# A change to a kernel

A Trainium2 kernel in raw Bass. Each change is traced through the code before it is run; then its result is given, and at the end why.

## The inputs

From the reference program:

~~~python
kernel_name = 'mk_cond_seq_d2_seqx_r8_58cd03'
~~~

The reference program's inputs, by name, type and shape:

~~~text
x: float32 [2, 512, 128]
cond_1024: float32 [2, 128]
L0_cond_ln1_g: float32 [128]
L0_cond_ln1_b: float32 [128]
L0_cond_ln2_g: float32 [128]
L0_cond_ln2_b: float32 [128]
L0_cond_ada_w: float32 [128, 768]
L0_cond_ada_b: float32 [768]
L0_cond_grid_wq: float32 [128, 128]
L0_cond_grid_wk: float32 [128, 128]
L0_cond_grid_wv: float32 [128, 128]
L0_cond_grid_wo: float32 [128, 128]
L0_cond_reg_wq: float32 [128, 128]
L0_cond_reg_wk: float32 [128, 128]
L0_cond_reg_wv: float32 [128, 128]
L0_cond_reg_wo: float32 [128, 128]
L0_cond_ent_wq: float32 [128, 128]
L0_cond_ent_wk: float32 [128, 128]
L0_cond_ent_wv: float32 [128, 128]
L0_cond_ent_wo: float32 [128, 128]
L0_cond_sem_wq: float32 [128, 128]
L0_cond_sem_wk: float32 [128, 128]
L0_cond_sem_wv: float32 [128, 128]
L0_cond_sem_wo: float32 [128, 128]
L0_cond_fus_wg: float32 [512, 4]
L0_cond_fus_bg: float32 [4]
L0_cond_fus_wo: float32 [128, 128]
L0_cond_ffn_w1: float32 [128, 512]
L0_cond_ffn_w2: float32 [512, 128]
L0_cond_ffn_w3: float32 [128, 512]
L1_cond_norm_g: float32 [128]
L1_cond_norm_b: float32 [128]
L1_cond_Wq: float32 [128, 128]
L1_cond_bq: float32 [128]
L1_cond_Wk: float32 [128, 128]
L1_cond_bk: float32 [128]
L1_cond_Wv: float32 [128, 128]
L1_cond_bv: float32 [128]
L1_cond_emb_W: float32 [128, 256]
L1_cond_emb_b: float32 [256]
L1_cond_sn_g: float32 [128]
L1_cond_sn_b: float32 [128]
L1_cond_out_W: float32 [128, 128]
L1_cond_out_b: float32 [128]
~~~

## The kernel

This version passes the check below. Parts that the changes do not touch are left out, as marked.

~~~python
from contextlib import ExitStack
import concourse.bass as bass
from concourse import mybir
F32 = mybir.dt.float32
BF16 = mybir.dt.bfloat16
ALU = mybir.AluOpType
ACT = mybir.ActivationFunctionType
AX = mybir.AxisListType
P = 128
B, S, D = 2, 512, 128
T = B * S
NT = T // P
QT = S // P
H, DH = 16, 8
G = 4
NG = H // G
F = 512
FT = F // P
# ... lines 19 to 41 stand in the diff
            return ctx.enter_context(nc.sbuf_tensor(name, shape, dt))
        def sem(name):
            return ctx.enter_context(nc.semaphore(name))
        qk_dram = [[nc.dram_tensor(f"qk_{t}{s}", [B * NG, G, DH, TERMS, S], BF16).ap() for s in "kq"] for t in "gs"]
        x_sb = sb("x_sb", [P, NT, D])
        pa = sb("pa", [P, A_END])
# ... lines 48 to 55 stand in the diff
        vb = sb("vb", [P, 4, QT, G, VW])
        prod = sb("prod", [P, 5 * NT * D])
        parts_mem = sb("parts", [P, 4, 3, B, S], BF16)
        kv = sb("kv", [P, 5, 2, NT, D])
        ql = sb("ql", [P, 2, NT, D])
        o_sb = sb("o_sb", [P, 2, QT, B * NG + 1, G * DH])
# ... lines 62 to 68 stand in the diff
        bst = sb("bst", [P, NT, 6])
        rstd = sb("rstd", [P, 4, NT])
# ... lines 71 to 77 left out
        ls = sb("ls", [P, 5 * NT * H])
        lsm = sb("lsm", [P, 2, NT * H])
        wop = sb("wop", [P, B, 4, D + 4])
        a_buf = parts_mem[:, :, :, :, :].rearrange("p a b c d -> p (a b c d)")[:, 0:8192].bitcast(F32) \
# ... lines 82 to 85 left out
        pv = prod[:, :].rearrange("p (n t d) -> p n t d", n=5, t=NT)
        o_loc = pv[:, 1:4:2]
        woT_sb = oev[:, :].rearrange("p (i c) -> p i c", i=4)
# ... lines 89 to 95 stand in the diff
        th = kvf[:, 4096:5120].rearrange("p (n s) -> p n s", n=2)
        hv = kvf[:, 5120:6144].rearrange("p (n s) -> p n s", n=2)
# ... lines 98 to 116 left out
        OUT_BANKS = ((0, 1, 7), (2, 3, 4), (0, 1, 6), (0, 1, 7))
        OW = D + 4
        LAST = ((0, 1, 7), (2, 3, 4))
        ps = ctx.enter_context(nc.psum_tensor("ps", [P, 8, 512], F32))
        def bank(i):
            return ps[:, i, :]
        names = """warm_in warmed x0_in x1_in pa_in wqk_in wb_in wo_in wc_in rw_in cst_in grid0_out sem0_out
# ... lines 124 to 129 left out
          var3 rstd3 xh3_ready xT3 nx3 qv_mm k_mm q_max qv_ready q_exp k_max k_exp kt_mm kt_sb ctx_mm ctx_sb qT qT_sb
          yl_mm var4 rstd4 xh4_ready xT4 h4 h4_tanh u4 z_mm o_ready gb_ready""".split()
# ... lines 132 to 138 stand in the diff
                count[0] += 1
                ins.then_inc(s, 1)
                eng.wait_ge(s, count[0])
# ... lines 142 to 145 left out
        def _(sp):
            xs = x.rearrange("b (t p) d -> b p t d", p=P)
            sp.dma_start(x_sb[:, 0:QT, :], xs[0]).then_inc(sm["x0_in"], 16)
            sp.dma_start(pa[:, :], pk_a).then_inc(sm["pa_in"], 16)
            sp.dma_start(x_sb[:, QT:NT, :], xs[1]).then_inc(sm["x1_in"], 16)
            sp.dma_start(wb[:, 0:512], pk_b[:, 0:512]).then_inc(sm["wqk_in"], 16)
# ... lines 152 to 159 stand in the diff
            def parts_out(i):
                b, n = i // 4, i % 4
                ty, side = n // 2, n % 2
                dst = qk_dram[ty][side].rearrange("(b g) h d j q -> b (g h d) j q", b=B)[b]
                runs = ((5, 1, 0), (3, 2, 0), (0, 3, 0)) if side else ((0, 3, 0), (3, 2, 1), (5, 1, 2))
                for k, (j0, c, first) in enumerate(runs):
                    sp.wait_ge(sm[f"part{k + 1}"], i + 1)
                    src = parts_mem[:, n, first:first + (c if side else 1), b, :]
                    sp.dma_start(dst[:, j0:j0 + c, :], src if side else src.broadcast_to([P, c, S])) \
# ... lines 169 to 183 stand in the diff
                    far = P - 1 - edge
                    end = (NT - 1) * (edge > 0)
                    for dst, src in ((kv[to:to + BULK, slot], kv[at:at + BULK, 1]),
                                     (kv[to + BULK:to + P - 1, slot], kv[at + BULK:at + P - 1, 1]),
                                     (kv[edge:edge + 1, slot, :, tile_to:tile_to + NT - 1],
                                      kv[far:far + 1, 1, :, tile_at:tile_at + NT - 1]),
                                     (kv[edge:edge + 1, slot, :, end], kv[edge:edge + 1, 1, :, end])):
# ... lines 191 to 197 stand in the diff
            sp.wait_ge(qk_out[1][0], OUTS)
            load(1, 0)
            for i in range(4, 8):
# ... lines 201 to 221 stand in the diff
                sp.dma_start(dst[:, pair], x_sb[:, 2 * pair:2 * pair + 2, :]).then_inc(sm["out_done"], 16)
            sp.wait_ge(sm["out_done"], 16 * (NT // 2))
        @block.gpsimd
        def _(gp):
            link = chainer(gp, sm["gp_chain"])
            link(gp.memset(mhalf[:, :], -0.5))
            def inv_std(k, eps, t0, t1, var, ready):
                gp.wait_ge(*var)
                link(gp.tensor_scalar(rstd[:, k, t0:t1], mv[:, k, t0:t1, 1], eps, None, ALU.add))
                gp.tensor_tensor(rstd[:, k, t0:t1], rstd[:, k, t0:t1], mhalf[:, t0:t1], ALU.pow).then_inc(ready, 1)
            for b in range(B):
                inv_std(0, 1e-6, QT * b, QT * (b + 1), (sm["var1"], b + 1), sm["rstd1"])
            gp.memset(vb[:, :, :, :, :], 1.0).then_inc(sm["ones_set"], 1)
            gp.wait_ge(sm["nx_ready"], 2)
# ... lines 236 to 249 stand in the diff
                ins = gp.tensor_tensor(pv[:, n], kv[:, n, 0], ql[:, 0 if n < 3 else 1], ALU.mult)
            link(ins)
            pg = prod[:, :].rearrange("p (g d) -> p g d", d=DH)
            link(gp.tensor_tensor(pg[:, :, 0:4], pg[:, :, 0:4], pg[:, :, 4:8], ALU.add))
            link(gp.tensor_tensor(pg[:, :, 0:2], pg[:, :, 0:2], pg[:, :, 2:4], ALU.add))
# ... lines 255 to 284 stand in the diff
            link(gp.tensor_tensor(cgb, cond, rw[:, R_OB:R_OB + P].unsqueeze(1).broadcast_to([P, B, D]), ALU.mult))
            for b in range(B):
                inv_std(1, 1e-6, QT * b, QT * (b + 1), (sm["var2"], b + 1), sm["rstd2"])
            for b in range(B):
                inv_std(2, 1e-5, QT * b, QT * (b + 1), (sm["var3"], b + 1), sm["rstd3"])
                t = slice(QT * b, QT * (b + 1))
                gp.wait_ge(sm["x2_done"], b + 1)
# ... lines 292 to 295 left out
        def max_evac(act, step, par):
            act.wait_ge(sm["mt_ready"], step + 1)
            act.activation(mrow[:, par, :], bank(7)[0:3 * G, 0:S // 2].bitcast(BF16), ACT.Copy).then_inc(sm["mt_evac"], 1)
        @block.scalar
        def _(act):
            link = chainer(act, sm["act_chain"])
            act.sem_inc(sm["st_free"], 2)
# ... lines 303 to 320 left out
            for t in range(NT):
                act.wait_ge(sm["tok_mm"], t + 1)
                bk = bank(2 + t % 4)
# ... lines 324 to 332 left out
            for j in range(NT, 3 * NT):
                act.wait_ge(sm["tok_mm"], j + 1)
                src = bank(2 + j % 4)
                if j < 2 * NT:
                    dst = kv[:, 1:4:2, :, j - NT, :]
                    act.activation(dst, src.rearrange("p (n a d) -> p n a d", n=2, a=2), ACT.Copy).then_inc(sm["tok_act"], 1)
# ... lines 339 to 343 left out
            def o_evac(n):
# ... lines 345 to 377 stand in the diff
                act.activation(nT[:, b, :], bank((5, 0)[b]), ACT.Identity, scale=ga[:, 1, b:b + 1],
# ... lines 379 to 393 left out
            def q_exp(b):
                act.wait_ge(sm["q_max"], b + 1)
                qb = q_sb[:, QT * b:QT * (b + 1), :]
                act.activation(qb, qb, ACT.Exp).then_inc(sm["q_exp"], 1)
# ... lines 398 to 444 left out
        def _(dve):
            link = chainer(dve, sm["dve_chain"])
# ... lines 447 to 475 left out
            dve.tensor_tensor(ba[:, :, :], ba[:, :, :], ada[:, 3:6, :], ALU.add).then_inc(sm["ga_ready"], 1)
# ... lines 477 to 480 left out
            dve.tensor_scalar(gr[:, :, D:2 * D], gr[:, :, D:2 * D], 0.5, None, ALU.mult).then_inc(sm["gr_ready"], 1)
            for i in range(9):
                if i < 8:
# ... lines 484 to 487 left out
                    dve.scalar_tensor_tensor(resid[i % 3], bank(4 + n), SCALE if n % 2 else 1.0, parts_mem[:, n, 0, b, :],
                                             ALU.mult, ALU.subtract).then_inc(sm["resid1"], 1)
                if i >= 1:
                    b, n = (i - 1) // 4, (i - 1) % 4
                    dve.wait_ge(sm["resid1"], i)
# ... lines 493 to 519 stand in the diff
                dve.reciprocal(orec[:, :].unsqueeze(2), t7[:, :, DH:DH + 1]).then_inc(sm["o_rec"], 1)
# ... lines 521 to 527 stand in the diff
                i, n, bk = ((0, 3, 6), (3, 1, 7))[k // 3]
                src = bank(bk)[:, 0:n * (D + 4)].rearrange("p (i c) -> p i c", i=n)
# ... lines 530 to 538 left out
                if k == 5:
                    ins.then_inc(sm["fold_sb"], 1)
                    dve.wait_ge(sm["fold_sb"], 1)
# ... lines 542 to 576 stand in the diff
                dve.wait_ge(sm["p_mm"], 2 * (k + 1))
# ... lines 578 to 586 left out
            def x1_pair(k):
                g = gate[:, k]
                dve.wait_ge(sm["gate_exp"], k + 1)
# ... lines 590 to 592 left out
                for m in range(8):
# ... lines 594 to 597 left out
                    src = bank(OUT_BANKS[k][j])[:, OW * i:OW * i + D] if i < 3 else \
# ... lines 599 to 608 left out
            def xhat(k, b, src, var, inv, ready):
                dve.wait_ge(inv, b + 1)
                dve.wait_ge(var, b + 1)
                for t in range(QT):
                    normalise(k, QT * b + t, xh[:, QT * b + t, :], src[:, t, :]).then_inc(ready, 1)
# ... lines 614 to 619 left out
            def stats2(b):
                dve.wait_ge(sm["x1_step"], 16 * (b + 1))
# ... lines 622 to 634 stand in the diff
                dve.scalar_tensor_tensor(hv[:, n % 2], th[:, n % 2], 1.0, bank(2 + 2 * (n % 2)), ALU.add, ALU.mult) \
# ... lines 636 to 638 left out
                dve.tensor_tensor(u_sb[:, f, b, :], hv[:, n % 2], bank(3 + 2 * (n % 2)), ALU.mult).then_inc(sm["u_ready"], 1)
            def x2(b):
# ... lines 641 to 644 left out
                dve.tensor_tensor(tiles(b), tiles(b), hb, ALU.add).then_inc(sm["x2_done"], 1)
# ... lines 646 to 649 left out
            def k_max(b):
# ... lines 651 to 654 left out
                dve.tensor_tensor(k[:, 2:3], pa[:, C_BK:C_BK + 1], k[:, 1:2], ALU.subtract).then_inc(sm["k_max"], 1)
# ... lines 656 to 748 left out
        def _(pe):
            pe.sem_inc(sm["ot_ready"], 1)
            pe.sem_inc(sm["a_free"], 2)
# ... lines 752 to 778 left out
            def token_product(j, halves=(0, 1)):
                dst = bank(2 + j % 4)
# ... lines 781 to 791 left out
                side, c = (nxb, 512 * (1 + j // NT)) if j < 2 * NT else (nxs, 1280)
# ... lines 793 to 816 left out
            def fold():
                pe.wait_ge(sm["woT_sb"], 1)
                for i in range(4):
                    dst = bank(6 + i // 3)[:, (D + 4) * (i % 3):(D + 4) * (i % 3 + 1)]
                    pe.matmul(dst[:, 0:D], woT_sb[:, i, :], wc[:, W_FWO:W_FWO + D], start=True, stop=True)
# ... lines 822 to 849 stand in the diff
                    ins = pe.matmul(bank(6)[VW * h:VW * (h + 1), q], vb[:, u, kt, h, :],
                                    a_buf[:, kt % 2, h, q], start=kt == 0 and half == 0, stop=kt == QT - 1 and half == 1)
# ... lines 852 to 869 stand in the diff
            pe.wait_ge(sm["gr_ready"], 1)
# ... lines 871 to 877 stand in the diff
                    if step == 0 and r == 7:
# ... lines 879 to 889 stand in the diff
                    pe.wait_ge(sm["loc_out"], 1)
                    pe.wait_ge(sm["s_max"], 16 * STEPS)
                elif t == QT:
                    pe.wait_ge(sm["o_norm"], STEPS + 1)
                elif t not in (1, QT + 1):
                    pe.wait_ge(sm["oT_sb"], t - 1)
                def tile(ty):
                    first = b * NG + 1
                    return o_sb[:, ty, q, first:first + NG, :].rearrange("p g c -> p (g c)")
                srcs = [tile(0), o_loc[:, 0, t, :], o_loc[:, 1, t, :], tile(1)]
                for i, src in enumerate(srcs):
                    ins = pe.transpose(bank((t % 2, 5 + t % 2 * 2)[b])[:, P * i:P * (i + 1)], src, ident)
                ins.then_inc(sm["oT"], 1)
            def out_product(t):
                k, j = t // 2, t % 2
                pe.wait_ge(sm["oT_sb"], (QT, QT, NT, NT)[k])
                if k == 0:
                    pe.wait_ge(sm["o_norm"], STEPS)
                elif k >= 2:
                    pe.wait_ge(sm["x1_step"], 8 if k == 2 else 24)
                    pe.wait_ge(sm["o_evac"], STEPS + 1)
                for i in range(4):
                    bk, c = (OUT_BANKS[k][j], OW * i) if i < 3 else (OUT_BANKS[k][2], OW * j)
# ... lines 913 to 960 stand in the diff
                if n >= 2:
# ... lines 962 to 1017 left out
            def xT2(b):
                pe.wait_ge(sm["oT_sb"], NT)
# ... lines 1020 to 1022 left out
            def xT4(b):
                transposes(LAST[b][0], xh, sm["xT4"], sm["xh4_ready"], QT * b)
            def keep_warm(bk, n):
                for _ in range(n):
                    pe.matmul(bank(bk)[:, 0:2 * P], ident_b, cb[:, :], start=True, stop=True)
            pe.wait_ge(sm["wc_in"], 16)
            for t in range(2, QT):
                out_product(t)
            pe.wait_ge(sm["x1_step"], 8)
            pe.wait_ge(sm["o_evac"], STEPS + 1)
# ... lines 1033 to 1037 left out
            pe.wait_ge(sm["oT_sb"], NT)
# ... lines 1039 to 1087 left out
def _constants():
    import numpy as np
# ... lines 1090 to 1097 stand in the diff
        kside[3 * t + 1] = -s * at
        kside[3 * t + 2] = s
# ... lines 1100 to 1115 stand in the diff
        if t % QT == 0:
# ... lines 1117 to 1124 stand in the diff
    from concourse.bass_utils import run_bass_kernel_spmd as run
# ... lines 1126 to 1132 stand in the diff
    cond = a["cond_1024"]
    cols = np.stack([l0["ln1_g"], l0["ln2_g"], l1["sn_g"], l0["ln1_b"], l0["ln2_b"], l1["sn_b"], l1["norm_g"], l1["norm_b"],
                     l1["bk"], cond[0], cond[1], block(ab, 1), block(ab, 4), block(eb, 0), block(ab, 0), block(ab, 3),
                     block(eb, 1)], 1)
    pk_a = np.concatenate([cols, block(aw, 1), block(aw, 4), block(ew, 0), block(aw, 0), block(aw, 3), block(ew, 1),
                           block(aw, 2), block(aw, 5), eye, hmask, lmask], 1)
    pk_b = np.concatenate([l0["grid_wk"], l0["grid_wq"], l0["sem_wk"], l0["sem_wq"],
# ... lines 1140 to 1142 left out
    w2 = l0["ffn_w2"].reshape(FT, P, D).transpose(1, 0, 2).reshape(P, FT * D)
    pk_c = np.concatenate([l0["grid_wo"], l0["reg_wo"], l0["ent_wo"], l0["sem_wo"], l0["fus_wo"], fwg,
# ... lines 1145 to 1151 stand in the diff
    args.append(nc.dram_tensor("out", (B, S, D), F32, kind="ExternalOutput").ap())
    program(nc, *args)
    r = run(nc, [arrays], core_ids=[0])
    return r.results[0]["out"]
~~~

## The check

Each version is built for the chip and then run in the instruction-level simulator with its race detector on. The run must end, and the outputs must be finite and agree with the reference within bounds. A version can fail by a data race, a semaphore race, a deadlock, NaN or inf, wrong values, a read of memory that it has not written, or a refusal by the build. The simulator fills memory that was never written with NaN and refuses most reads of bytes that still belong to an earlier tile.

## Change 1, to the kernel above

~~~diff
--- before.py
+++ after.py
@@ -19,23 +19,27 @@
 SCALE = 1.0 / DH ** 0.5
 TERMS = 6
 DATA = TERMS * DH
-MROW = 64
+HALF = P // 2
+BIAS = 3 * QT
+MROW = DATA + BIAS
+PARTS = 3
+CROWS = HALF - DATA
 OUTS = 16 * 2 * 3
-LOADS = 16 * (2 + 1)
-ROWS = MROW + 3 * G
+LOADS = 16 * 2 * 2
 STEPS = 2 * B * NG
 VW = 32
 WARM = 20
-LOOPED = STEPS // 4 - 1
 T_AT = (5, 7, 9, 11)
 O_AT = (6, 7)
 BULK = 112
+HEADS = (1, 0, 3, 2)
+LOC_SOFT = 3
 C_GAIN, C_BIAS, C_NG, C_NB, C_BK, C_COND, C_ADA, C_END = 0, 3, 6, 7, 8, 9, 11, 17
 A_W, A_GW, A_ID, A_HM, A_LM, A_END = (C_END + n for n in (0, 768, 1024, 1152, 1280, 1304))
 R_G, R_BQ, R_BV, R_OB, R_COND, R_FB, R_END = 0, 256, 384, 512, 640, 896, 900
 W_WO, W_FWO, W_FWG, W_W1, W_W3, W_W2, W_QV, W_K, W_OUT, W_END = (
     0, 512, 640, 656, 1168, 1680, 2192, 2448, 2576, 2704)
-def program(nc, x, pk_a, pk_b, pk_c, rows, cst_bf, stk_c, stk_o, out):
+def program(nc, x, pk_a, pk_b, pk_c, rows, cst_bf, stk_c, out):
     ctx = ExitStack()
     with ctx:
         def sb(name, shape, dt=F32):
@@ -48,8 +52,8 @@
         wb = sb("wb", [P, 1536])
         wc = sb("wc", [P, W_END])
         rw = sb("rw", [P, R_END])
-        cb = sb("cb", [P, 2 * P], BF16)
-        stk = sb("stk", [ROWS, 4, 2, G, S], BF16)
+        cb = sb("cb", [P, 6 * P], BF16)
+        stk = sb("stk", [P, 4, 2, G // 2, S], BF16)
         nxb = sb("nx", [P, B, S])
         nxs = sb("nxs", [P, B, S])
         vc = sb("vc", [P, 2, B * NG, QT, G * DH])
@@ -62,7 +66,7 @@
         oev = sb("oev", [P, S])
         mneg = sb("mneg", [P, 2, G * QT])
         mres = sb("mres", [P, 2, G * QT])
-        mprt = sb("mprt", [P, 2, QT, 3, G], BF16)
+        mprt = sb("mprt", [P, 2, QT, G, PARTS], BF16)
         mrow = sb("mrow", [G * 3, 2, S], BF16)
         orec = sb("orec", [P, QT * G])
         mv = sb("mv", [P, 4, NT, 2])
@@ -89,7 +93,11 @@
         ident = pa[:, A_ID:A_ID + P]
         hmask = pa[:, A_HM:A_HM + P]
         lmask = pa[:, A_LM:A_LM + 3 * NT]
-        ident_b, diag_b = cb[:, 0:P], cb[:, P:2 * P]
+        ident_b = cb[:, 0:P]
+        def ident_h(half, f):
+            return cb[HALF * half:HALF * (half + 1), P * (2 + f):P * (3 + f)]
+        def diag_h(half, f):
+            return cb[HALF * half:HALF * (half + 1), P * (4 + f):P * (5 + f)]
         oT_sb = kvf[:, 0:2048].rearrange("p (n i c) -> p n i c", n=QT, i=4)
         xh = kvf[:, 2048:3072].rearrange("p (t d) -> p t d", t=NT)
         nT = kvf[:, 3072:4096].rearrange("p (b s) -> p b s", b=B)
@@ -132,7 +140,7 @@
         sm = {n: sem(n) for n in names}
         load_done = [sem(f"load_done{u}") for u in range(4)]
         v_done = [sem(f"v_done{u}") for u in range(4)]
-        m_done = [sem(f"m_done{u}") for u in range(4)]
+        m_done = [[sem(f"m_done{u}_{p}") for p in range(2)] for u in range(4)]
         def chainer(eng, s):
             count = [0]
             def link(ins):
@@ -152,8 +160,8 @@
             sp.dma_start(rw[:, :], rows).then_inc(sm["rw_in"], 16)
             sp.dma_start(wb[:, 512:1536], pk_b[:, 512:1536]).then_inc(sm["wb_in"], 16)
             stk_r = stk[:, :, :, :, :].rearrange("r a b c d -> r (a b c d)")
-            sp.dma_start(stk_r[DATA:MROW, :], stk_c).then_inc(sm["cst_in"], 16)
-            sp.dma_start(stk_r[MROW:ROWS, :], stk_o).then_inc(sm["cst_in"], 16)
+            for half in range(2):
+                sp.dma_start(stk_r[HALF * half + DATA:HALF * (half + 1), :], stk_c).then_inc(sm["cst_in"], 16)
             sp.dma_start(cb[:, :], cst_bf).then_inc(sm["cst_in"], 16)
             sp.dma_start(wc[:, 0:W_W1], pk_c[:, 0:W_W1]).then_inc(sm["wo_in"], 16)
             sp.dma_start(wc[:, W_W1:W_END], pk_c[:, W_W1:W_END]).then_inc(sm["wc_in"], 16)
@@ -169,15 +177,17 @@
                         .then_inc(qk_out[ty][b], 16)
             def load(u, bg):
                 for side in range(2):
-                    src = qk_dram[u % 2][side].rearrange("n h d j q -> n (d j) h q")
-                    sp.dma_start(stk[0:DATA, u, side, :, :], src[bass.ds(bg, 1)].rearrange("o r h q -> (o r) h q")) \
-                        .then_inc(load_done[u], 16)
-                sp.dma_start(stk[MROW:ROWS, u, 1, :, :].rearrange("r h q -> r (h q)"), stk_o[:, G * S:2 * G * S]) \
-                    .then_inc(load_done[u], 16)
-            def max_rows(step, u):
+                    src = qk_dram[u % 2][side].rearrange("n (p s) d j q -> n s (d j) p q", s=2)
+                    for half in range(2):
+                        sp.dma_start(stk[HALF * half:HALF * half + DATA, u, side, :, :], src[bg, half]) \
+                            .then_inc(load_done[u], 16)
+            def max_rows(step):
+                u = step % 4
                 sp.wait_ge(sm["mt_evac"], step + 1)
-                sp.dma_start(stk[MROW:ROWS, u, 1, :, :],
-                             mrow[:, u % 2, :].unsqueeze(1).broadcast_to([3 * G, G, S])).then_inc(m_done[u], 16)
+                for h in HEADS:
+                    at = HALF * (h % 2) + MROW
+                    sp.dma_start(stk[at:at + PARTS, u, 1, h // 2, :],
+                                 mrow[PARTS * h:PARTS * (h + 1), u % 2, :]).then_inc(m_done[u][h // 2], 16)
             def neighbours():
                 sp.wait_ge(sm["tok_act"], 3 * NT)
                 for slot, to, at, edge, tile_to, tile_at in ((0, 1, 0, 0, 1, 0), (2, 0, 1, P - 1, 0, 1)):
@@ -191,7 +201,6 @@
                         sp.dma_start(dst, src).then_inc(sm["kv_moved"], 16)
             for i in range(3):
                 parts_out(i)
-            sp.wait_ge(sm["cst_in"], 48)
             sp.wait_ge(qk_out[0][0], OUTS)
             load(0, 0)
             parts_out(3)
@@ -201,21 +210,16 @@
                 parts_out(i)
             for u in range(2, 4):
                 load(u, 1)
-            max_rows(0, 0)
+            max_rows(0)
             neighbours()
             for ty in range(2):
                 sp.wait_ge(qk_out[ty][1], OUTS)
-            def steps(it, last):
-                for u in range(4):
-                    n = 4 * it + u
-                    if not (last and u == 3):
-                        max_rows(n + 1, (u + 1) % 4)
-                    if not last:
-                        sp.wait_ge(sm["a_free"], 2 + 4 * (n + 1))
-                        load(u, 2 * (it + 1) + u // 2)
-            with sp.Fori(0, LOOPED) as it:
-                steps(it, False)
-            steps(LOOPED, True)
+            for n in range(STEPS):
+                if n + 1 < STEPS:
+                    max_rows(n + 1)
+                if n + 4 < STEPS:
+                    sp.wait_ge(sm["a_free"], 2 + 4 * (n + 1))
+                    load(n % 4, (n + 4) // 2)
             for pair in range(NT // 2):
                 sp.wait_ge(sm["o_ready"], pair + 1)
                 dst = out.rearrange("b (n t p) d -> p (b n) t d", n=2, p=P)
@@ -236,14 +240,30 @@
             for par in range(2):
                 gp.tensor_copy(nxs[:, :, par::2], nxb[:, :, 1 - par::2]).then_inc(sm["nxs_ready"], 1)
             l5 = ls[:, :].rearrange("p (n c) -> p n c", n=5)
-            def spread_v(u, bg):
-                gp.tensor_copy(vb[:, u, :, :, 0:DH].rearrange("p k h (o c) -> p o k h c", o=1),
-                               vc[:, u % 2, bass.ds(bg, 1)].rearrange("p o k (h c) -> p o k h c", h=G)) \
-                    .then_inc(v_done[u], 1)
+            def spread_v(n):
+                u, bg = n % 4, n // 2
+                gp.tensor_copy(vb[:, u, :, :, 0:DH].rearrange("p k h c -> p k h c"),
+                               vc[:, u % 2, bg].rearrange("p k (h c) -> p k h c", h=G)).then_inc(v_done[u], 1)
+            def split(step):
+                par = step % 2
+                m = mneg[:, par, :].rearrange("p (q h) -> p q h", h=G)
+                r = mres[:, par, :].rearrange("p (q h) -> p q h", h=G)
+                gp.wait_ge(sm["s_max"], 16 * (step + 1))
+                if step >= 2:
+                    gp.wait_ge(sm["mt_ready"], step - 1)
+                gp.tensor_copy(mprt[:, par, :, :, 0], m).then_inc(sm["split_step"], 1)
+                gp.wait_ge(sm["split_step"], 3 * step + 1)
+                gp.tensor_tensor(r, m, mprt[:, par, :, :, 0], ALU.subtract).then_inc(sm["split_step"], 1)
+                gp.wait_ge(sm["split_step"], 3 * step + 2)
+                gp.tensor_copy(mprt[:, par, :, :, 1], r).then_inc(sm["split_step"], 1)
+                gp.wait_ge(sm["split_step"], 3 * step + 3)
+                gp.tensor_tensor(mprt[:, par, :, :, 2], r, mprt[:, par, :, :, 1], ALU.subtract).then_inc(sm["m_split"], 1)
             gp.wait_ge(sm["ones_set"], 1)
             gp.wait_ge(sm["tok_act"], 2 * NT)
-            for u in range(4):
-                spread_v(u, u // 2)
+            for n in range(4):
+                spread_v(n)
+            split(0)
+            split(1)
             gp.wait_ge(sm["tok_act"], 4 * NT)
             gp.wait_ge(sm["kv_moved"], 16 * 8)
             for n in range(5):
@@ -255,30 +275,43 @@
             link(gp.tensor_tensor(ls[:, :].unsqueeze(2), pg[:, :, 0:1], pg[:, :, 1:2], ALU.add))
             lr = ls[:, 0:3 * NT * H].rearrange("p (n h) -> p n h", h=H)
             gp.tensor_tensor(lr, lr, lmask.unsqueeze(2).broadcast_to([P, 3 * NT, H]), ALU.add).then_inc(sm["loc_scores"], 1)
-            with gp.Fori(0, LOOPED) as it:
-                for u in range(4):
-                    gp.wait_ge(sm["a_free"], 2 + 4 * (4 * it + u + 1))
-                    spread_v(u, 2 * (it + 1) + u // 2)
-            gp.wait_ge(sm["loc_max"], 1)
-            gp.tensor_tensor(l5[:, 0:3, :], l5[:, 0:3, :], lsm[:, 0:1, :].broadcast_to([P, 3, NT * H]), ALU.subtract)
-            gp.tensor_tensor(l5[:, 3:5, :], l5[:, 3:5, :], lsm[:, 1:2, :].broadcast_to([P, 2, NT * H]), ALU.subtract) \
-                .then_inc(sm["loc_soft"], 1)
-            gp.wait_ge(sm["loc_exp"], 1)
-            link(gp.tensor_tensor(lsm[:, :, :], l5[:, 0:4:3, :], l5[:, 1:5:3, :], ALU.add))
-            gp.tensor_tensor(lsm[:, 0, :], lsm[:, 0, :], l5[:, 2, :], ALU.add).then_inc(sm["loc_sum"], 1)
-            for n in range(5):
+            def local_weights(n):
                 w = ls[:, n * NT * H:(n + 1) * NT * H].unsqueeze(2).broadcast_to([P, NT * H, DH])
-                ins = gp.tensor_tensor(pv[:, n].rearrange("p t (h d) -> p (t h) d", d=DH),
-                                       kv[:, n, 1].rearrange("p t (h d) -> p (t h) d", d=DH), w, ALU.mult)
-            link(ins)
-            link(gp.tensor_tensor(pv[:, 0], pv[:, 0], pv[:, 1], ALU.add))
-            gp.tensor_tensor(o_loc[:, 0], pv[:, 0], pv[:, 2], ALU.add)
-            link(gp.tensor_tensor(o_loc[:, 1], pv[:, 3], pv[:, 4], ALU.add))
-            gp.wait_ge(sm["loc_inv"], 4)
-            for a in range(2):
-                o8 = o_loc[:, a].rearrange("p t (h d) -> p (t h) d", d=DH)
-                ins = gp.tensor_tensor(o8, o8, lsm[:, a, :].unsqueeze(2).broadcast_to([P, NT * H, DH]), ALU.mult)
-            ins.then_inc(sm["loc_out"], 1)
+                link(gp.tensor_tensor(pv[:, n].rearrange("p t (h d) -> p (t h) d", d=DH),
+                                      kv[:, n, 1].rearrange("p t (h d) -> p (t h) d", d=DH), w, ALU.mult))
+            def local_part(n):
+                if n == LOC_SOFT:
+                    gp.wait_ge(sm["loc_max"], 1)
+                    gp.tensor_tensor(l5[:, 0:3, :], l5[:, 0:3, :], lsm[:, 0:1, :].broadcast_to([P, 3, NT * H]), ALU.subtract)
+                    gp.tensor_tensor(l5[:, 3:5, :], l5[:, 3:5, :], lsm[:, 1:2, :].broadcast_to([P, 2, NT * H]),
+                                     ALU.subtract).then_inc(sm["loc_soft"], 1)
+                elif n == LOC_SOFT + 2:
+                    gp.wait_ge(sm["loc_exp"], 1)
+                    link(gp.tensor_tensor(lsm[:, :, :], l5[:, 0:4:3, :], l5[:, 1:5:3, :], ALU.add))
+                    gp.tensor_tensor(lsm[:, 0, :], lsm[:, 0, :], l5[:, 2, :], ALU.add).then_inc(sm["loc_sum"], 1)
+                    local_weights(0)
+                elif n == LOC_SOFT + 3:
+                    local_weights(1)
+                    local_weights(2)
+                elif n == LOC_SOFT + 4:
+                    local_weights(3)
+                    local_weights(4)
+                elif n == LOC_SOFT + 5:
+                    link(gp.tensor_tensor(pv[:, 0], pv[:, 0], pv[:, 1], ALU.add))
+                    gp.tensor_tensor(o_loc[:, 0], pv[:, 0], pv[:, 2], ALU.add)
+                    link(gp.tensor_tensor(o_loc[:, 1], pv[:, 3], pv[:, 4], ALU.add))
+                elif n == LOC_SOFT + 6:
+                    gp.wait_ge(sm["loc_inv"], 1)
+                    for a in range(2):
+                        o8 = o_loc[:, a].rearrange("p t (h d) -> p (t h) d", d=DH)
+                        ins = gp.tensor_tensor(o8, o8, lsm[:, a, :].unsqueeze(2).broadcast_to([P, NT * H, DH]), ALU.mult)
+                    ins.then_inc(sm["loc_out"], 1)
+            for n in range(STEPS - 2):
+                if n + 4 < STEPS:
+                    gp.wait_ge(sm["a_free"], 2 + 4 * (n + 1))
+                    spread_v(n + 4)
+                split(n + 2)
+                local_part(n)
             gp.wait_ge(sm["rw_in"], 16)
             cond = rw[:, R_COND:R_COND + 256].rearrange("p (b d) -> p b d", b=B)
             gp.tensor_scalar(cgh, cond, 0.5, None, ALU.mult)
@@ -345,33 +378,30 @@
                 act.wait_ge(sm["a_free"], 4 * n + 2)
                 act.wait_ge(sm["ot_ready"], n + 1)
                 act.activation(oev[:, :], bank(6), ACT.Copy).then_inc(sm["o_evac"], 1)
-            def steps(it, last):
-                for u in range(4):
-                    n = 4 * it + u
-                    for kt in range(QT):
-                        act.wait_ge(sm["a_free"], 4 * n + kt + 1)
-                        for p in range(2):
-                            act.wait_ge(sm["st_ready"], 8 * n + 2 * kt + p + 1)
-                            act.activation(a_buf[:, kt % 2, 2 * p:2 * p + 2, :], ps[:, 2 + 2 * p:4 + 2 * p, :], ACT.Exp) \
-                                .then_inc(sm["st_free"], 1)
-                            if kt == 0 and p == 1:
-                                o_evac(n)
-                            if kt == 2 and p == 1 and not (last and u == 3):
-                                max_evac(act, n + 1, (u + 1) % 2)
-                        if last and u == 0 and kt == 1:
-                            act.wait_ge(sm["loc_soft"], 1)
-                            act.activation(ls[:, :], ls[:, :], ACT.Exp).then_inc(sm["loc_exp"], 1)
-                        if last and u == 3 and kt == 2:
-                            gate_exp(0)
+            def step(n):
+                for kt in range(QT):
+                    act.wait_ge(sm["a_free"], 4 * n + kt + 1)
+                    for p in range(2):
+                        act.wait_ge(sm["st_ready"], 8 * n + 2 * kt + p + 1)
+                        act.activation(a_buf[:, kt % 2, 2 * p:2 * p + 2, :], ps[:, 2 + 2 * p:4 + 2 * p, :], ACT.Exp) \
+                            .then_inc(sm["st_free"], 1)
+                        if kt == 0 and p == 1:
+                            o_evac(n)
+                        if kt == 1 and p == 0 and n + 1 < STEPS:
+                            max_evac(act, n + 1, (n + 1) % 2)
+                    if n == LOC_SOFT + 1 and kt == 0:
+                        act.wait_ge(sm["loc_soft"], 1)
+                        act.activation(ls[:, :], ls[:, :], ACT.Exp).then_inc(sm["loc_exp"], 1)
+                    if n == STEPS - 1 and kt == 2:
+                        gate_exp(0)
             def gate_exp(k):
                 act.wait_ge(sm["logits"], k + 1)
                 act.activation(gate[:, k], gate[:, k], ACT.Exp).then_inc(sm["gate_exp"], 1)
             act.wait_ge(sm["grid1_out"], OUTS)
             act.wait_ge(sm["sem1_out"], OUTS)
             act.wait_ge(sm["primed"], 1)
-            with act.Fori(0, LOOPED) as it:
-                steps(it, False)
-            steps(LOOPED, True)
+            for n in range(STEPS):
+                step(n)
             o_evac(STEPS)
             def nx2(b):
                 act.wait_ge(sm["xT2"], b + 1)
@@ -493,27 +523,12 @@
                     dve.wait_ge(sm["part2"], i)
                     dve.tensor_tensor(parts_mem[:, n, 2, b, :], resid[(i - 1) % 3], parts_mem[:, n, 1, b, :], ALU.subtract) \
                         .then_inc(sm["part3"], 1)
-            def row_max(step, r, par):
+            def row_max(step, r):
+                if r == 0 and step >= 2:
+                    dve.wait_ge(sm["m_split"], step - 1)
                 dve.wait_ge(sm["s_ready"], 16 * step + r + 1)
-                dve.tensor_reduce(mneg[:, par, r:r + 1], bank(r % 2), AX.X, ALU.max, negate=True) \
+                dve.tensor_reduce(mneg[:, step % 2, r:r + 1], bank(r % 2), AX.X, ALU.max, negate=True) \
                     .then_inc(sm["s_max"], 1)
-            def split(step, par, k):
-                m = mneg[:, par, :].rearrange("p (h q) -> p q h", h=G)
-                r = mres[:, par, :].rearrange("p (h q) -> p q h", h=G)
-                if k == 0:
-                    dve.wait_ge(sm["s_max"], 16 * (step + 1))
-                else:
-                    dve.wait_ge(sm["split_step"], 4 * step + k)
-                if k == 0:
-                    dve.tensor_copy(mprt[:, par, :, 0, :], m).then_inc(sm["split_step"], 1)
-                elif k == 1:
-                    dve.tensor_tensor(r, m, mprt[:, par, :, 0, :], ALU.subtract).then_inc(sm["split_step"], 1)
-                elif k == 2:
-                    dve.tensor_copy(mprt[:, par, :, 1, :], r).then_inc(sm["split_step"], 1)
-                elif k == 3:
-                    dve.tensor_tensor(r, r, mprt[:, par, :, 1, :], ALU.subtract).then_inc(sm["split_step"], 1)
-                else:
-                    dve.tensor_copy(mprt[:, par, :, 2, :], r).then_inc(sm["m_split"], 1)
             def o_inv(n):
                 t7 = bank(7).rearrange("p (n c) -> p n c", c=VW)
                 dve.wait_ge(sm["ot_ready"], n + 2)
@@ -521,7 +536,7 @@
             def o_norm(n, ty, slot):
                 t4d = bank(7).rearrange("p (q h c) -> p q h c", q=QT, c=VW)
                 dve.wait_ge(sm["o_rec"], n + 1)
-                dst = o_sb[:, ty, :, bass.ds(slot, 1), :].rearrange("p q o (h d) -> p q (o h) d", d=DH)
+                dst = o_sb[:, ty, :, slot, :].rearrange("p q (h d) -> p q h d", d=DH)
                 inv = orec[:, :].rearrange("p (q h) -> p q h", q=QT).unsqueeze(3).broadcast_to([P, QT, G, DH])
                 dve.tensor_tensor(dst, t4d[:, :, :, 0:DH], inv, ALU.mult).then_inc(sm["o_norm"], 1)
             def fold(k):
@@ -542,35 +557,30 @@
                     dve.memset(bank(6), 1.0).then_inc(sm["primed"], 1)
             for step in range(2):
                 for r in range(4 * G):
-                    row_max(step, r, step)
-                    if step == 1 and r < 5:
-                        split(0, 0, r)
+                    row_max(step, r)
                     if step == 0 and 8 <= r < 14:
                         fold(r - 8)
-            def steps(it, last):
-                for u in range(4):
-                    n = 4 * it + u
-                    ahead = not (last and u >= 2)
-                    for kt in range(QT):
-                        for r in range(4 * kt, 4 * kt + 4):
-                            if ahead:
-                                row_max(n + 2, r, u % 2)
-                            if r < 5 and not (last and u == 3):
-                                split(n + 1, (u + 1) % 2, r)
-                            if r == 4:
-                                o_inv(n)
-                            if r == 5:
-                                o_norm(n, (u + 1) % 2, 2 * it + (u + 1) // 2)
-                            if last and u == 2 and r in T_AT:
-                                t = T_AT.index(r)
-                                dve.wait_ge(sm["oT"], t + 1)
-                                dve.tensor_copy(oT_sb[:, t], bank(t % 2).rearrange("p (i c) -> p i c", i=4)) \
-                                    .then_inc(sm["oT_sb"], 1)
-                            if last and (u, r) in ((0, 11), (0, 15), (1, 3), (1, 7)):
-                                c = NT * H // 4 * (2 * u + (r % 8 == 7 or r == 15))
-                                dve.wait_ge(sm["loc_sum"], 1)
-                                dve.reciprocal(lsm[:, :, c:c + NT * H // 4], lsm[:, :, c:c + NT * H // 4]) \
-                                    .then_inc(sm["loc_inv"], 1)
+            def step_max(n):
+                ahead = n + 2 < STEPS
+                for r in range(4 * G):
+                    if ahead:
+                        row_max(n + 2, r)
+                    if r == 8:
+                        o_inv(n)
+                    if r == 9:
+                        o_norm(n, (n + 1) % 2, (n + 1) // 2)
+                    if n == LOC_SOFT and r == 3:
+                        dve.wait_ge(sm["loc_scores"], 1)
+                        link(dve.tensor_tensor(lsm[:, :, :], l5[:, 0:4:3, :], l5[:, 1:5:3, :], ALU.max))
+                        dve.tensor_tensor(lsm[:, 0, :], lsm[:, 0, :], l5[:, 2, :], ALU.max).then_inc(sm["loc_max"], 1)
+                    if n == LOC_SOFT + 4 and r == 3:
+                        dve.wait_ge(sm["loc_sum"], 1)
+                        dve.reciprocal(lsm[:, :, :], lsm[:, :, :]).then_inc(sm["loc_inv"], 1)
+                    if n == STEPS - 2 and r in T_AT:
+                        t = T_AT.index(r)
+                        dve.wait_ge(sm["oT"], t + 1)
+                        dve.tensor_copy(oT_sb[:, t], bank(t % 2).rearrange("p (i c) -> p i c", i=4)) \
+                            .then_inc(sm["oT_sb"], 1)
             def gate_logits(k):
                 g, g3 = gate[:, k], gate_3[:, k]
                 b0, _, b3 = OUT_BANKS[k]
@@ -622,13 +632,9 @@
                 norm_stats(1, b, tiles(b), sm["var2"], done=2)
             def xh2(b):
                 xhat(1, b, tiles(b), sm["var2"], sm["rstd2"], sm["xh2_ready"])
-            with dve.Fori(0, LOOPED) as it:
-                steps(it, False)
             l5 = ls[:, :].rearrange("p (n c) -> p n c", n=5)
-            dve.wait_ge(sm["loc_scores"], 1)
-            link(dve.tensor_tensor(lsm[:, :, :], l5[:, 0:4:3, :], l5[:, 1:5:3, :], ALU.max))
-            dve.tensor_tensor(lsm[:, 0, :], lsm[:, 0, :], l5[:, 2, :], ALU.max).then_inc(sm["loc_max"], 1)
-            steps(LOOPED, True)
+            for n in range(STEPS):
+                step_max(n)
             def ffn(b, f):
                 n = FT * b + f
                 dve.wait_ge(sm["h_tanh"], n + 1)
@@ -822,28 +828,45 @@
                     ins = pe.matmul(dst[:, D:D + 4], woT_sb[:, i, :], wc[:, W_FWG + 4 * i:W_FWG + 4 * (i + 1)],
                                     start=True, stop=True)
                 ins.then_inc(sm["fold_mm"], 1)
-            def score(u, r, step):
-                h, q = r // QT, r % QT
+            def score(step, r):
+                u, half, q, pair = step % 4, r % 2, r // G, r % G // 2
+                at = HALF * half
                 dst = bank(r % 2)
-                if step is not None:
+                if 16 * step + r >= 2:
                     pe.wait_ge(sm["s_max"], 16 * step + r - 1)
-                ins = pe.matmul(dst, stk[:, u, 1, h, P * q:P * (q + 1)], stk[:, u, 0, h, :], start=True, stop=u % 2 == 1)
-                if u % 2 == 0:
-                    ins = pe.matmul(dst[:, P * q:P * (q + 1)], ident_b, diag_b, start=False, stop=True)
-                ins.then_inc(sm["s_ready"], 1)
-            def score_t(u, kt, h, step):
-                if h % 2 == 0:
-                    pe.wait_ge(sm["st_free"], 8 * step + 2 * kt + h // 2 + 1)
-                dst = bank(2 + h)
-                ins = pe.matmul(dst, stk[:, u, 0, h, P * kt:P * (kt + 1)], stk[:, u, 1, h, :], start=True, stop=u % 2 == 1)
-                if u % 2 == 0:
-                    ins = pe.matmul(dst[:, P * kt:P * (kt + 1)], ident_b, diag_b, start=False, stop=True)
-                if h % 2 == 1:
+                ins = pe.matmul(dst, stk[at:at + MROW, u, 1, pair, P * q:P * (q + 1)], stk[at:at + MROW, u, 0, pair, :],
+                                start=True, stop=u % 2 == 1)
+                if u % 2 == 1:
+                    ins.then_inc(sm["s_ready"], 1)
+            def score_diag(step, r, f):
+                half, q = r % 2, r // G
+                if step % 2 == 0:
+                    ins = pe.matmul(bank(r % 2)[:, P * q:P * (q + 1)], ident_h(half, f), diag_h(half, f),
+                                    start=False, stop=f == 1)
+                    if f == 1:
+                        ins.then_inc(sm["s_ready"], 1)
+            def score_t(step, kt, h):
+                u, half, pair = step % 4, h % 2, h // 2
+                at = HALF * half
+                if half == 1:
+                    pe.wait_ge(sm["st_free"], 8 * step + 2 * kt + pair + 1)
+                ins = pe.matmul(bank(2 + h), stk[at:at + MROW + PARTS, u, 0, pair, P * kt:P * (kt + 1)],
+                                stk[at:at + MROW + PARTS, u, 1, pair, :], start=True, stop=u % 2 == 1)
+                if u % 2 == 1 and half == 0:
                     ins.then_inc(sm["st_ready"], 1)
-            def weighted(u, kt, step, half):
+            def score_t_diag(step, kt, h, f):
+                half = h % 2
+                if step % 2 == 0:
+                    ins = pe.matmul(bank(2 + h)[:, P * kt:P * (kt + 1)], ident_h(half, f), diag_h(half, f),
+                                    start=False, stop=f == 1)
+                    if half == 0 and f == 1:
+                        ins.then_inc(sm["st_ready"], 1)
+            def weighted(step, kt, half):
+                u = step % 4
                 if half == 0:
                     pe.wait_ge(sm["st_free"], 2 + 8 * step + 2 * kt + 2)
                     if kt == 0:
+                        pe.wait_ge(v_done[u], step // 4 + 1)
                         pe.wait_ge(sm["o_evac"], step + 1)
                 q = slice(S // 2 * half, S // 2 * (half + 1))
                 for h in range(G):
@@ -852,18 +875,20 @@
                 if half == 1:
                     ins.then_inc(sm["a_free"], 1)
             def o_back(n):
-                pe.wait_ge(sm["mt_evac"], n + 1)
+                pe.wait_ge(sm["mt_evac"], min(n + 2, STEPS))
                 pe.wait_ge(sm["o_evac"], n + 1)
                 for q in range(QT):
                     ins = pe.transpose(bank(7)[:, P * q:P * (q + 1)], oev[:, P * q:P * (q + 1)], ident)
                 ins.then_inc(sm["ot_ready"], 1)
-            def max_t(step, par, normed):
+            def max_t(step):
                 pe.wait_ge(sm["m_split"], step + 1)
-                if normed is not None:
-                    pe.wait_ge(sm["o_norm"], normed)
+                if step >= 2:
+                    pe.wait_ge(sm["o_norm"], step - 1)
+                elif step == 1:
+                    pe.wait_ge(sm["mt_evac"], 1)
                 for q in range(QT):
-                    ins = pe.transpose(bank(7)[0:3 * G, P // 2 * q:P // 2 * (q + 1)].bitcast(BF16),
-                                       mprt[:, par, q].rearrange("p c h -> p (c h)"), ident_b)
+                    ins = pe.transpose(bank(7)[0:PARTS * G, HALF * q:HALF * (q + 1)].bitcast(BF16),
+                                       mprt[:, step % 2, q].rearrange("p h c -> p (h c)"), ident_b)
                 ins.then_inc(sm["mt_ready"], 1)
             pe.wait_ge(sm["cst_in"], 48)
             pe.wait_ge(sm["nxs_ready"], 2)
@@ -871,7 +896,9 @@
             for step in range(2):
                 pe.wait_ge(load_done[step], LOADS)
                 for r in range(4 * G):
-                    score(step, r, step if 16 * step + r >= 2 else None)
+                    score(step, r)
+                    for f in range(2):
+                        score_diag(step, r, f)
                     token_unit(16 * step + r)
                     if step == 0 and r == 3:
                         wo_transposes()
@@ -879,11 +906,14 @@
                         fold()
                     if step == 1 and r == 8:
                         pe.wait_ge(sm["fold_sb"], 1)
-                        max_t(0, 0, None)
-            pe.wait_ge(m_done[0], 16)
+                        max_t(0)
             pe.wait_ge(sm["tok_act"], 4 * NT)
-            for h in range(G):
-                score_t(0, 0, h, 0)
+            for h in HEADS:
+                if h % 2 == 1:
+                    pe.wait_ge(m_done[0][h // 2], 32)
+                score_t(0, 0, h)
+                for f in range(2):
+                    score_t_diag(0, 0, h, f)
             def out_t(t):
                 b, q = t // QT, t % QT
                 if t == 0:
@@ -913,48 +943,43 @@
                     ins = pe.matmul(bank(bk)[:, c:c + OW], oT_sb[:, t % QT, i, :], wop[:, t // QT, i, :],
                                     start=True, stop=True)
                 ins.then_inc(sm["p_mm"], 1)
-            def steps(it, last):
-                for u in range(4):
-                    n = 4 * it + u
-                    ahead = not (last and u >= 2)
-                    w = (u + 2) % 4
-                    for kt in range(QT):
-                        if kt == 0 and ahead:
-                            pe.wait_ge(load_done[w], LOADS * (it + 1 + (u >= 2)))
-                        more = not (last and u == 3 and kt == 3)
-                        if kt == 3 and more:
-                            pe.wait_ge(m_done[(u + 1) % 4], 16 * (it + 1 + (u == 3)))
-                        def st(h):
-                            if more and kt < 3:
-                                score_t(u, kt + 1, h, n)
-                            elif more:
-                                score_t((u + 1) % 4, 0, h, n + 1)
-                        def s(i):
-                            if ahead:
-                                score(w, 4 * kt + i, n + 2)
-                            elif u == 2 and 4 * kt + i in T_AT:
-                                out_t(T_AT.index(4 * kt + i))
-                            elif u == 3 and 4 * kt + i in O_AT:
-                                out_product(O_AT.index(4 * kt + i))
-                        s(0)
-                        st(0)
-                        st(1)
-                        s(1)
-                        if kt == 0:
-                            pe.wait_ge(v_done[u], it + 1)
-                        weighted(u, kt, n, 0)
-                        s(2)
-                        st(2)
-                        st(3)
-                        s(3)
-                        if kt == 1 and not (last and u == 3):
-                            max_t(n + 1, (u + 1) % 2, n + 1)
-                        weighted(u, kt, n, 1)
-                        if kt == 0:
-                            o_back(n)
-            with pe.Fori(0, LOOPED) as it:
-                steps(it, False)
-            steps(LOOPED, True)
+            def score_pair(n, kt, j):
+                s, t = (n + 2, 4 * kt + j), (n, kt + 1, HEADS[j])
+                if kt == QT - 1:
+                    t = (n + 1, 0, HEADS[j])
+                    if n + 1 < STEPS and j % 2 == 0:
+                        pe.wait_ge(m_done[(n + 1) % 4][j // 2], 32 * ((n + 1) // 4 + 1))
+                ahead, more = n + 2 < STEPS, t[0] < STEPS
+                if ahead:
+                    score(*s)
+                if more:
+                    score_t(*t)
+                for f in range(2):
+                    if ahead:
+                        score_diag(*s, f)
+                    if more:
+                        score_t_diag(*t, f)
+                r = 4 * kt + j
+                if n == STEPS - 2 and r in T_AT:
+                    out_t(T_AT.index(r))
+                elif n == STEPS - 1 and r in O_AT:
+                    out_product(O_AT.index(r))
+            def step(n):
+                for kt in range(QT):
+                    if kt == 0 and n + 2 < STEPS:
+                        pe.wait_ge(load_done[(n + 2) % 4], LOADS * ((n + 2) // 4 + 1))
+                    score_pair(n, kt, 0)
+                    score_pair(n, kt, 1)
+                    weighted(n, kt, 0)
+                    score_pair(n, kt, 2)
+                    score_pair(n, kt, 3)
+                    weighted(n, kt, 1)
+                    if kt == 0 and n + 1 < STEPS:
+                        max_t(n + 1)
+                    if kt == 1:
+                        o_back(n)
+            for n in range(STEPS):
+                step(n)
             def h_products(b, f):
                 n = FT * b + f
                 pe.wait_ge(sm["nx2"], b + 1)
@@ -1090,8 +1115,8 @@
     bf = mybir.dt.np(BF16)
     tok = np.arange(S)
     tile, at = tok // P, tok % P
-    kside = np.zeros((MROW - DATA, S), np.float32)
-    qside = np.zeros((MROW - DATA, S), np.float32)
+    kside = np.zeros((BIAS, S), np.float32)
+    qside = np.zeros((BIAS, S), np.float32)
     for t in range(QT):
         s = np.sign(tile - t).astype(np.float32)
         kside[3 * t] = -s * P * (tile - t)
@@ -1100,16 +1125,16 @@
         qside[3 * t] = tile == t
         qside[3 * t + 1] = tile == t
         qside[3 * t + 2] = (tile == t) * at
-    stk_c = np.zeros((MROW - DATA, 4, 2, G, S), np.float32)
+    stk_c = np.zeros((CROWS, 4, 2, G // 2, S), np.float32)
     for u in (0, 2):
-        stk_c[:, u, 0] = kside[:, None, :]
-        stk_c[:, u, 1] = qside[:, None, :]
-    stk_o = np.zeros((3, G, 4, 2, G, S), np.float32)
-    for h in range(G):
-        stk_o[:, h, :, 0, h] = 1.0
+        stk_c[:BIAS, u, 0] = kside[:, None, :]
+        stk_c[:BIAS, u, 1] = qside[:, None, :]
+    stk_c[BIAS:BIAS + PARTS, :, 0] = 1.0
     i = np.arange(P)
     diag = -np.abs(i[:, None] - i[None, :]).astype(np.float32)
-    cst_bf = np.concatenate([np.eye(P, dtype=np.float32), diag], 1)
+    eye = np.eye(P, dtype=np.float32)
+    halves = [np.concatenate([m[HALF * f:HALF * (f + 1)]] * 2, 0) for m in (eye, diag) for f in range(2)]
+    cst_bf = np.concatenate([eye, diag] + halves, 1)
     hmask = (i[:, None] // DH == i[None, :] // DH).astype(np.float32)
     lmask = np.zeros((P, 3, NT), np.float32)
     for t in range(NT):
@@ -1117,8 +1142,7 @@
             lmask[0, 0, t] = -1e9
         if t % QT == QT - 1:
             lmask[P - 1, 2, t] = -1e9
-    return (np.eye(P, dtype=np.float32), hmask, lmask.reshape(P, 3 * NT), cst_bf.astype(bf),
-            stk_c.reshape(MROW - DATA, -1).astype(bf), stk_o.reshape(3 * G, -1).astype(bf))
+    return eye, hmask, lmask.reshape(P, 3 * NT), cst_bf.astype(bf), stk_c.reshape(CROWS, -1).astype(bf)
 def kernel(**inputs):
     import numpy as np
     import concourse.bacc as bacc
@@ -1126,7 +1150,7 @@
     a = {k: np.asarray(v) for k, v in inputs.items()}
     l0 = {k[8:]: v for k, v in a.items() if k.startswith("L0_cond_")}
     l1 = {k[8:]: v for k, v in a.items() if k.startswith("L1_cond_")}
-    eye, hmask, lmask, cst_bf, stk_c, stk_o = _constants()
+    eye, hmask, lmask, cst_bf, stk_c = _constants()
     def block(w, j):
         return w[..., P * j:P * (j + 1)]
     aw, ab, ew, eb = l0["ada_w"], l0["ada_b"], l1["emb_W"], l1["emb_b"]
@@ -1145,7 +1169,7 @@
                            l0["ffn_w1"], l0["ffn_w3"], w2, l1["Wq"], l1["Wv"], l1["Wk"], l1["out_W"]], 1)
     row = np.concatenate([block(ab, 2), block(ab, 5), l1["bq"], l1["bv"], l1["out_b"], cond[0], cond[1], l0["fus_bg"]])
     arrays = {"x": a["x"], "pk_a": pk_a, "pk_b": pk_b, "pk_c": pk_c, "rows": np.broadcast_to(row, (P, R_END)),
-              "cst_bf": cst_bf, "stk_c": stk_c, "stk_o": stk_o}
+              "cst_bf": cst_bf, "stk_c": stk_c}
     arrays = {k: np.ascontiguousarray(v) for k, v in arrays.items()}
     nc = bacc.Bacc("TRN2", target_bir_lowering=False, num_devices=1)
     args = [nc.dram_tensor(k, v.shape, mybir.dt.from_np(v.dtype), kind="ExternalInput").ap() for k, v in arrays.items()]
~~~

### Trace

1. Hunks in order, no judgement.
- Constants: HALF=64, BIAS=12, MROW=60, PARTS=3, CROWS=16, LOADS=64, HEADS, LOC_SOFT. LOOPED goes; T_AT and O_AT=(6, 7) stay.
- `cb` grows to 6P; `stk` becomes [P,4,2,2,S], two heads per pair in halves 0-63 and 64-127; `mprt` becomes (q, h, part).
- `ident_h`/`diag_h` views; `m_done` is per slot and pair.
- SP: constants per half, new `load`, four-DMA `max_rows`, an unrolled step loop.
- GpSimd: `spread_v(n)`, `split` moved here from DVE, local attention cut into `local_part`.
- ACT: unrolled `step`; `max_evac` at kt 1, p 0.
- DVE: `row_max` waits m_split; o_inv/o_norm move from r 4/5 to r 8/9; local max and reciprocal inside the loop.
- PE: `score`/`score_t` on half arrays with split diagonals, `max_t` moved to kt 0, `o_back` moved from kt 0 to kt 1.
- Host: constants reshaped, stk_o removed.

2. Do the stk rows agree? Data is rows 0-47, bias 48-59, ones/max 60-62 of each half. stk_c has 16 rows, so 48-63 are all written before the max DMA. `score` reads 60 rows and `score_t` reads 63. `load` maps head 2p+s to half s, pair p. Rows agree, and nothing unwritten is read.

3. Does mneg's order match? r gives q=r//4, half=r%2, pair=r%4//2, so head=r%4 and r=4q+h. `split` views (q h). mprt (h c) transposes to row 3h+c, and max_rows sends `mrow[PARTS * h:PARTS * (h + 1)` to head h's half and pair. This matches.

4. Do the diagonals sum correctly? cb columns 2P..4P hold the two halves of eye, each stacked twice, and 4P..6P those of diag. f=0 plus f=1 sums over all 128 rows of eye^T diag. Correct for either half.

5. Could two row tiles write one PSUM bank? The Trainium skill says different row tiles into one bank × quadrant collide. `score` puts half 0 in bank 0 and half 1 in bank 1; `score_t` half 0 goes to banks 2 and 4, half 1 to 3 and 5. Each diagonal uses its score's own half. The banks stay separate.

6. Semaphore totals: load has 2 sides × 2 halves × 16 = 64 = LOADS. m_done gets 2 × 16 = 32 per pair and step; PE waits 32*(step//4+1). split_step has three increments, with waits 3*step+1, +2, +3. m_split rises by one per step. Each DMA wait is for the full count, as the skill requires.

7. Is mneg overwritten while split reads it? row_max(2) waits m_split 1, the last instruction of split(0). mprt reuse in split(2) waits mt_ready 1, so max_t(0) has read it. mrow parity: max_rows(n-1) is covered by PE's m_done wait before score_t(n-1), which precedes the st_ready ACT needs in step n. These are closed.

8. First trips, for stalls. max_t(0) at step 1, r 8 needs split(0): s_max 16 and GpSimd's tok_act 16. The printed unit count is consistent with that, though token_unit and part of ACT are left out. split(1) precedes the kv_moved wait, so max_t(1) in PE step 0 does not need the local scores. Then o_back(0) waits mt_evac 2; ACT's max_evac(1) needs st_ready 3, issued in PE kt 0. It proceeds.

9. Middle trip, n=5. max_t(6) waits m_split 7 and o_norm 5 (through o_norm(4)). After kt 1, o_back(5) waits mt_evac 7 and raises ot_ready to 1+6=7. DVE passes r 0-7 with row_max(7), then o_inv(5) at r 8 waits ot_ready 7. PE's scores up to r 7 need only row maxima before that. No cycle.

10. Step 14: out_t(0) at r 5 and out_t(1) at r 7 precede o_back(14); DVE copies at r 5 and 7 before o_inv(14) at r 8, which needs ot_ready 16 = 1+15. out_t(2), out_t(3) follow. This order works.

11. Step 15: does anything need o_back(15) before it is issued? PE reaches kt=1, j=2, so r=6, and `elif n == STEPS - 1 and r in O_AT` calls out_product(0). There k=0, and the unchanged lines say `if k == 0:` then `pe.wait_ge(sm["o_norm"], STEPS)`, a wait for 16. o_norm rises once per DVE step, so 16 comes from o_norm(15). In DVE step 15, o_inv(15) at r 8 runs `dve.wait_ge(sm["ot_ready"], n + 2)`, that is 17. ot_ready stands at 1 + o_back(0..14) = 16.

12. The seventeenth comes from o_back(15), now issued under `if kt == 1: o_back(n)`, after score_pair(15,1,2), score_pair(15,1,3) and weighted(15,1,1). PE's queue stands at the wait inside score_pair(15,1,2). PE waits for DVE's o_norm(15), DVE waits for PE's o_back(15): a cycle. In the removed code o_back ran at kt 0, before r 6, and the wait could be met.

13. Could o_norm hold an unseen initial increment? The left-out DVE lines cannot be read, but `out_t` waits `STEPS + 1` for the last normalised tile, which fits 17 increments from o_norm(0) to o_norm(16) with no start value. The old max_t wait of n+1 after o_back(n) fits the same count. An extra increment would make those waits pass a step early.

14. Remaining: GpSimd local parts. split(5) precedes the loc_max wait in iteration 3; DVE gives loc_max at step 3, r 3, after loc_scores, which precedes the GpSimd loop. ACT's loc_soft wait in step 4 follows. No cycle there. GpSimd operands are all SBUF.

15. Weighing: rows, heads, banks and counts hold. The cycle in step 15 is met on every schedule, since both waits sit in fixed program order on PE and DVE. The forecast is a hang at out_product(0), with no earlier fault found in the printed lines.

Verdict before the run: it deadlocks (chance of passing: 4 in 100).

### Result

The version was refused by the build.

~~~text
AssertionError: matmul output free dimension mismatch: expected 768 (rhs free dimension), but got 256
  line 1177, in kernel: program(nc, *args)
  line 754, in program: @block.tensor
  line 1064, in _: keep_warm(5, 8)
  line 1052, in keep_warm: pe.matmul(bank(bk)[:, 0:2 * P], ident_b, cb[:, :], start=True, stop=True)
~~~

## Trying a fix

The message puts a 768-column `rhs` against a 256-column output. `keep_warm` writes `bank(bk)[:, 0:2 * P]`, 256 columns, and streams `cb[:, :]`. The change widened `cb` from `2 * P` to `6 * P`, which is 768, so a slice that meant the whole of the old tensor outgrew its output. The first 256 columns still hold `eye` and `diag`, so `cb[:, 0:2 * P]` restores the operand; a wider output would exceed 512 columns. The other printed whole use, the load from `cst_bf`, must stay whole. Behind this refusal stands the cycle of steps 11 and 12: `out_product(0)` at r 6 waits for `o_norm(15)`, while `o_back(15)` follows r 7. Its wait protects bank 7, so `O_AT` moves past `o_back`, to 8 and 9.

~~~diff
--- before.py
+++ after.py
@@ -31,5 +31,5 @@
 WARM = 20
 T_AT = (5, 7, 9, 11)
-O_AT = (6, 7)
+O_AT = (8, 9)
 BULK = 112
 HEADS = (1, 0, 3, 2)
@@ -1050,5 +1050,5 @@
             def keep_warm(bk, n):
                 for _ in range(n):
-                    pe.matmul(bank(bk)[:, 0:2 * P], ident_b, cb[:, :], start=True, stop=True)
+                    pe.matmul(bank(bk)[:, 0:2 * P], ident_b, cb[:, 0:2 * P], start=True, stop=True)
             pe.wait_ge(sm["wc_in"], 16)
             for t in range(2, QT):
~~~

Both operands now have 256 columns. `o_back(15)` precedes r 8, so DVE can reach `o_norm(15)` and release `out_product(0)`. The new risk is ACT's `gate_exp(0)` after kt 2: it likely needs `p_mm` 2 through `logits`. Both products come at r 8 and 9, and `weighted(15, 2, 0)` needs only exponentials that precede that wait, so no new cycle appears. Left-out lines and races never yet simulated keep the chance below certainty. Chance of passing: 77 in 100.

The patched version failed with a data race.

~~~text
PsumBankConflict: PSUM bank conflict (core 0): PE WRITE(ps) and the earlier DVE READ(ps) both use PSUM bank 7, partitions 0-31, and nothing orders them: the earlier instruction is DVE instruction #348 and engine PE is only synchronized with DVE instructions through #346. Two engines may not access one 2048-byte PSUM bank within the same 32-partition quadrant at the same time, reads included and whether or not their bytes overlap (here partitions 0-127 on DVE and 0-127 on PE): the bank is one single-ported RAM per partition and the hardware does not arbitrate. On trn2 the NEFF runs to completion and NRT reports TRAINIUM_NC_ERROR_TYPE_PSUM_COLLISION (NRT_EXEC_COMPLETED_WITH_ERR, code 1004), a colliding read can return corrupted data and a colliding Activation or DVE write is mostly dropped; measured for every pairing of a PE write, an Activation read or write and a DVE read or write in one block, clean across quadrants and across banks. Order the two with a semaphore wait, or put them on different banks. (neuron-cc's scheduler fences such pairs, in a pass concourse does not run; Tile s
~~~

### A second try, on top of the first

The build fault and the cycle are gone; the run now shows a race that they hid. A full-height PE write meets a DVE read of bank 7. Writing `o_back(n)` needs `o_norm(n - 1)` finished. The change's `max_t(step)` waits for `o_norm` only to `step - 1`, so `max_t(n + 1)` gives `o_back(n)` its `o_norm` count of n. In step 15 there is no `max_t(16)`: PE last saw 14, where the old `max_t(15)` asked for 15. In step 14 PE also follows DVE's copy at r 7 through `oT_sb` 2; `o_inv(14)` and `o_norm(14)` come next, likely instructions 347 and 348. `o_back` itself can wait for n, which also covers `o_inv` through `o_rec`.

~~~diff
--- before.py
+++ after.py
@@ -877,4 +877,6 @@
             def o_back(n):
                 pe.wait_ge(sm["mt_evac"], min(n + 2, STEPS))
+                if n >= 1:
+                    pe.wait_ge(sm["o_norm"], n)
                 pe.wait_ge(sm["o_evac"], n + 1)
                 for q in range(QT):
~~~

`o_back(15)` now waits for fifteen normalisations, so `o_norm(14)` has left bank 7. `o_back(14)` and the transposes at r 5 and 7 precede it in PE order, so DVE can deliver that count without step 15. Earlier waits are already met by `max_t`, and the next `o_norm` increment follows the transposes, so no semaphore race is added. The remaining risk is the code after the loop, not yet simulated, and the output values. Chance of passing: 82 in 100.

The patched version passed the check.

The run confirms the three edits together; no run tested the move of `O_AT` alone against the cycle, and the patched version was not run on a chip. The patch cures the faults for the check. The products give up r 6 and 7. Of the waits added in `o_back`, only that for n = 15 adds order. "a race that they hid" is inexact: moving `O_AT` opened it. Instructions 347 and 348 remain a guess.

## Why change 1 failed

The deciding rule, that the output and the rhs have equal free dimensions, comes from the message. The Trainium skill's TensorE page agrees in substance: a matmul computes `lhsT.T @ rhs`, so output columns are rhs columns. Before the change the full slice in `keep_warm` was safe only because `cb` was exactly `2 * P` wide.

The race that the first try met rests on the rule for PSUM: two engines may not access one bank in the same 32-partition quadrant at the same time, whether or not their bytes overlap. Before the change, `max_t(15)` waited for `o_norm` 15 in step 14, ahead of `o_back(15)`. In the failing version the wait of `out_product(0)` at r 6 stood ahead of `o_back(15)`, but that wait could not be met. At r 8 it comes after `o_back(15)`, which then needs a wait of its own.

On a chip. The build refuses this version, so no program exists and nothing reaches a chip.

The trace in hindsight. Step 1 recorded that "`cb` grows to 6P", but no later step looked for other readers of `cb`. Step 4 checked only the new half views. The missed reader is printed in the kernel: comparing the two widths in `keep_warm` would have given the refusal before any run.

Step 15 ranked the hang first "with no earlier fault found", although a build refusal precedes any execution. The cycle of steps 11 and 12 stands on the printed lines, but no run showed it: the build refused the version that had it, and the patched version has `O_AT = (8, 9)`, past `o_back(15)`.

Step 5 holds for the score banks that it checked. No step traced bank 7 in the kernel's step 15, where `o_back(15)` waited only for `mt_evac` capped at `STEPS` and for `o_evac`; neither covers `o_norm(14)`. The first try checked its move of `O_AT` for new cycles, but not for the order that the wait of `out_product(0)` had given at r 6. The second run found that gap.

To carry over. When a change resizes a shared buffer, find every untouched full slice of it, such as `cb[:, :]`, and compare its new width with the other operands of that instruction. When a repair moves a wait, check what else that wait was ordering.
